# A change to a kernel

A Trainium2 kernel in raw Bass. Each change is traced through the code before it is run; then its result is given, and at the end why.

## The inputs

From the reference program:

~~~python
kernel_name = 'mk_vit_tower_cls_d1_tok_img256_r4_c111fc'
~~~

The reference program's inputs, by name, type and shape:

~~~text
x: float32 [128, 64, 64, 3]
cls_tok: float32 [1, 1, 64]
L0_tok_fc0_w: float32 [3, 32]
L0_tok_fc0_b: float32 [32]
L0_tok_ln0_g: float32 [32]
L0_tok_ln0_b: float32 [32]
L0_tok_w1r: float32 [4, 32, 32, 12, 12]
L0_tok_w1i: float32 [4, 32, 32, 12, 12]
L0_tok_w2r: float32 [4, 32, 32, 12, 12]
L0_tok_w2i: float32 [4, 32, 32, 12, 12]
L0_tok_conv_w: float32 [4, 32, 32]
L0_tok_conv_b: float32 [4, 32]
L0_tok_ln_g: float32 [4, 32]
L0_tok_ln_b: float32 [4, 32]
L0_tok_fc1_w: float32 [32, 128]
L0_tok_fc1_b: float32 [128]
L0_tok_fc2_w: float32 [128, 64]
L0_tok_fc2_b: float32 [64]
L0_tok_fc3_w: float32 [64, 1]
L0_tok_fc3_b: float32 [1]
L0_attn_W_xproj: float32 [64, 64]
L0_attn_W_xbproj: float32 [16, 64]
L0_attn_W_dt: float32 [64, 16]
L0_attn_b_dt: float32 [64]
L0_attn_A_log: float32 [64, 16]
L0_attn_D_skip: float32 [64]
L0_attn_W_out: float32 [64, 64]
L0_ffn_ln1_w: float32 [64]
L0_ffn_ln2_w: float32 [64]
L0_ffn_wq: float32 [64, 64]
L0_ffn_wk: float32 [32, 64]
L0_ffn_wv: float32 [32, 64]
L0_ffn_wo: float32 [64, 64]
L0_ffn_router_w: float32 [8, 64]
L0_ffn_w1: float32 [8, 170, 64]
L0_ffn_w2: float32 [8, 64, 170]
L0_ffn_w3: float32 [8, 170, 64]
~~~

## The kernel

This version passes the check below. Parts that the changes do not touch are left out, as marked.

~~~python
from collections import namedtuple
from contextlib import ExitStack
import concourse.bass as bass
import numpy as np
from concourse import mybir
F32 = mybir.dt.float32
ACT = mybir.ActivationFunctionType
ALU = mybir.AluOpType
AX = mybir.AxisListType
NI = 128
S = 64
C = 32
LAYERS = 4
NK = 13
NY = 12
T26 = 2 * NK
B24 = 2 * NY
PX = 2048
CH = 512
MODE = 4 * C
EPS = 1e-5
def constants():
    x = np.arange(S)
    ang = 2 * np.pi / S
    bx = np.zeros((S, NK, 2))
    by = np.zeros((S, NY, 2))
    for k in range(NK):
# ... lines 28 to 34 left out
    forward = bx.reshape(S, NK, 2).transpose(0, 2, 1).reshape(S, T26)
# ... lines 36 to 44 left out
    t["center"] = np.eye(C) - 1.0 / C
# ... lines 46 to 69 left out
    t["combine"] = m.reshape(128, 512)
    return {k: v.astype(np.float32) for k, v in t.items()}
def mixing_weights(w1r, w1i, w2r, w2i):
    out = np.zeros((w1r.shape[0], NY, 4, C, NK, C), np.float32)
# ... lines 74 to 77 left out
    return out.reshape(w1r.shape[0], NY, 4 * C, NK * C)
def build_tokenizer(nc, io, place, h0, debug=None):
    pairs = NI // 2
    halves = pairs // 2
    with ExitStack() as ctx:
        def sb(name, shape):
            return ctx.enter_context(nc.sbuf_tensor("sb_" + name, shape, F32))
        def sem(name):
            return ctx.enter_context(nc.semaphore(name))
        table = sb("table", [128, max(p[2] for p in place.values())])
        def const(name):
            r, a, b = place[name]
            return table[0:r, a:b]
        act_d = nc.dram_tensor("act_scratch", (pairs, 128, PX), F32).ap()
        x_d = nc.dram_tensor("spectrum_in", (NI, NY, 4 * C * NK), F32).ap()
# ... lines 93 to 100 left out
        conv_raw = sb("conv_raw", [C, C])
        conv_rep = sb("conv_rep", [C, 128])
        conv_col = sb("conv_col", [128, C])
        conv_block = sb("conv_block", [128, 128])
        bias_raw = sb("bias_raw", [C, 1])
        bias_cols = sb("bias_cols", [C, 128])
        ones = sb("ones", [128, 128])
        gain = sb("gain", [128, 1])
        shift = sb("shift", [128, 1])
# ... lines 110 to 132 left out
        f2_sb = [sb(f"f2_sb{p}", [112, 16 * T26]) for p in range(2)]
        dense1 = [sb(f"dense1_{p}", [128, CH]) for p in range(4)]
        dense2 = [sb(f"dense2_{p}", [128, CH]) for p in range(4)]
        head_rows = [sb(f"head_rows{h}", [128, CH]) for h in range(2)]
        w_raw = [sb(f"w_raw{p}", [128, NK * C]) for p in range(2)]
        w_sum = [sb(f"w_sum{p}", [128, NK]) for p in range(2)]
        w_cen = [sb(f"w_cen{p}", [128, NK * C]) for p in range(2)]
        w_mix = [sb(f"w_mix{p}", [128, NK * MODE]) for p in range(2)]
        x_in = [sb(f"x_in{p}", [NI, NK * MODE]) for p in range(2)]
        x_t = [sb(f"x_t{p}", [128, 4 * NI]) for p in range(2)]
        y_sb = [sb(f"y_sb{p}", [NI, NK * MODE]) for p in range(2)]
        H = [ctx.enter_context(nc.psum_tensor(f"H{j}", [128, CH], F32)) for j in range(4)]
        TC = ctx.enter_context(nc.psum_tensor("TC", [128, CH], F32))
        TP = ctx.enter_context(nc.psum_tensor("TP", [128, CH], F32))
        M = [ctx.enter_context(nc.psum_tensor(f"M{j}", [128, CH], F32)) for j in range(2)]
# ... lines 148 to 153 stand in the diff
        conv_pe = sem("conv_pe")
        ld = [sem(f"pixels_in{p}") for p in range(2)]
        zl = [sem(f"z_loaded{p}") for p in range(2)]
        st_a = [sem(f"act_stored{p}") for p in range(2)]
        st_x = [sem(f"f2_stored{p}") for p in range(2)]
        st_h = [sem(f"head_stored{p}") for p in range(2)]
        a_done = sem("stepA_done")
        v_ready = sem("v_ready")
        h_ready = sem("h_ready")
        sq_ready = sem("sq_ready")
        var_ready = sem("var_ready")
        rstd_ready = sem("rstd_ready")
        unit_ready = sem("unit_ready")
        tc_ready = sem("tc_ready")
        act_ready = sem("act_ready")
# ... lines 169 to 177 left out
        w_in = [sem(f"w_in{p}") for p in range(2)]
# ... lines 179 to 183 left out
        w_mix_s = sem("w_mixed")
# ... lines 185 to 191 left out
        fc2_act = sem("fc2_act")
        fc3_done = sem("fc3_done")
        fold_pe = sem("fold_pe")
        fold_set = sem("fold_set")
        head_ready = sem("head_ready")
        def at_least(eng, s, n):
            if not isinstance(n, int) or n > 0:
                eng.wait_ge(s, n)
        images = io["x"].rearrange("(n i) h w c -> n (i h) (w c)", i=2)
        y_view = y_d.rearrange("(n i) q f -> n q i f", i=2)
        heads = h0.rearrange("n x y -> (n x y)").rearrange("(n h w v f) -> n h v w f", h=2, w=4, v=2, f=CH)
        x_view = x_d.rearrange("(n i) y m -> n i y m", i=2)
        GROUPS = [(0, 4), (4, 4), (8, 4), (12, 1)]
        def sp_load(e, P, p, n, first):
            if first:
# ... lines 207 to 214 stand in the diff
        def sp_store_act(e, P, p, n):
            e.wait_ge(act_ready, 8 * P + 4 * p + 4)
            e.dma_start(act_d[n], act_out[p][:, :]).then_inc(st_a[p], 16)
        def sp_store_spectrum(e, P, p, n):
            e.wait_ge(f2_ready, 2 * P + p + 1)
            for i in range(2):
                e.dma_start(x_d[n * 2 + i].rearrange("y (b m) -> (y b) m", b=4),
                            f2_sb[p][64 * i:64 * i + 48, :]).then_inc(st_x[p], 16)
        def sp_store(e, P, p, n, last):
            if last:
                for half in range(2):
                    e.wait_ge(head_ready, 2 * n + half + 1)
                    for v in range(2):
                        e.dma_start(heads[n][half, v], head_rows[half][v:128:32, :]).then_inc(st_h[half], 16)
                return
            sp_store_act(e, P, p, n)
            sp_store_spectrum(e, P, p, n)
        PAIRS0 = LAYERS * pairs
        HEAD0 = 4 * PAIRS0
        def pe_first(e, P, p, front, back, back2):
            it = 2 * P + p
            g0 = 4 * it
            def images_turned():
# ... lines 238 to 240 left out
                for u in range(2):
                    e.transpose(M[u][0:96, 0:128], image_in[p][:, 96 * u:96 * u + 96],
                                const("ident")).then_inc(a_done, 1)
            def lift(c, q, j):
                at_least(e, unit_ready, c - 3)
                e.matmul(H[j][:, :], image_t[q][:, 128 * (j // 2):128 * (j // 2) + 128],
                         fc0_block[:, 512 * (j % 2):512 * (j % 2) + 512],
                         start=True, stop=True).then_inc(h_ready, 1)
            def to_channels(c, k):
                e.wait_ge(px_ready, c + 1)
                at_least(e, act_ready, c)
                for u in range(4):
                    mm = e.transpose(TC[:, 128 * u:128 * u + 128], act_px[k % 2][:, 128 * u:128 * u + 128],
                                     const("ident"))
                mm.then_inc(tc_ready, 1)
            def forward_x(k, pr):
                if k == 0:
                    at_least(e, gathered, 2 * pr)
                elif k == 2:
# ... lines 260 to 262 left out
                for h in range(2):
                    dst = TP[64 * h:64 * h + 52, :].rearrange("p (c y) -> p y c", y=32)[:, at:at + 16, :]
                    mm = e.matmul(dst, const("f1"), src[:, :, 16 * h:16 * h + 16], start=True, stop=True,
                                  skip_group_check=True)
                mm.then_inc(fx_done, 1)
            def turn(pr):
# ... lines 269 to 272 left out
                for u in range(2):
                    for b in range(4):
                        at = 128 * (4 * u + b)
                        mm = e.transpose(M[u][:, 128 * b:128 * b + 116], spread[0:116, at:at + 128],
                                         const("ident")[0:116, 0:116])
                    mm.then_inc(f1_done, 1)
            def forward_y(pr):
                e.wait_ge(f1_ready, 2 * pr + 2)
                for i in range(2):
                    src = f1_sb[:, :].rearrange("p (c i t) -> p c i t", c=16, i=2)[:, :, i, :]
                    mm = e.matmul(M[1][64 * i:64 * i + 48, 0:16 * T26], const("f2"), src, start=True, stop=True,
# ... lines 284 to 312 left out
        def act_first(e, P, p, front, back, back2):
            it = 2 * P + p
            g0 = 4 * it
            def squares(c, j):
                e.wait_ge(h_ready, c + 1)
                at_least(e, var_ready, c - 1)
                e.activation(square[j % 2][:, :].rearrange("p (y c) -> p y c", c=C + 1)[:, :, 0:C],
                             H[j][:, :].rearrange("p (y c) -> p y c", c=C), ACT.Square,
                             scale=float(C) ** -0.5).then_inc(sq_ready, 1)
            def gather(half, pr):
                e.wait_ge(fx_done, 4 * pr + 2 * half + 2)
                at_least(e, f1_done, 2 * pr)
                e.activation(spread[0:116, :].rearrange("p (c y) -> p c y", c=16)[:, :, 32 * half:32 * half + 32],
                             TP[0:116, :].rearrange("p (c y) -> p c y", c=16), ACT.Copy).then_inc(gathered, 1)
# ... lines 327 to 331 left out
            def spectrum(q, pr, stored):
                e.wait_ge(f2_done, pr + 1)
                at_least(e, st_x[q], stored)
                e.activation(f2_sb[q][:, :], M[1][0:112, 0:16 * T26], ACT.Copy).then_inc(f2_ready, 1)
            def channels_out(c, q, k):
                e.wait_ge(tc_ready, c + 1)
                if k == 0:
                    at_least(e, st_a[q], 16 * (P if p else P - 1))
# ... lines 340 to 368 left out
        def dve_first(e, P, p, front, back, back2):
# ... lines 370 to 375 left out
            def normal(c, k):
# ... lines 377 to 379 left out
                e.tensor_tensor(rows, H[k][:, :].rearrange("p (y c) -> p y c", c=C),
                                rstd[k][:, :].unsqueeze(2).to_broadcast([128, 16, C]), ALU.mult).then_inc(unit_ready, 1)
                e.wait_ge(unit_ready, c + 1)
                e.tensor_tensor(rows, rows, gain_row[:, :].unsqueeze(1).to_broadcast([128, 16, C]),
# ... lines 384 to 386 left out
                e.tensor_tensor(act_px[k % 2][:, :].rearrange("p (y c) -> p y c", c=C), rows,
                                shift_row[:, :].unsqueeze(1).to_broadcast([128, 16, C]), ALU.add).then_inc(px_ready, 1)
# ... lines 389 to 404 left out
        def pe_mid(e, P, p, front, back, back2, layer):
            it = 2 * P + p
            g0 = 4 * it
            def inverse_x(u):
                if u == 0:
                    e.wait_ge(zl[p], 32 * (P - halves + 1))
# ... lines 411 to 413 left out
                gb = const("gb").rearrange("q (h t n) -> q t h n", h=2, t=2)
# ... lines 415 to 420 left out
            def conv(j):
# ... lines 422 to 425 left out
                for u in range(4):
                    b = 4 * j + u
                    e.matmul(H[j][:, 128 * u:128 * u + 128], act_in[p][:, 128 * b:128 * b + 128],
                             conv_block[:, :], start=(u == 0), stop=False, skip_group_check=True)
            def inverse_y(j):
# ... lines 431 to 433 left out
                e.matmul(H[j][:, :], const("ga")[at:at + 52, :], v_sb[at:at + 52, CH * (j // 2):CH * (j // 2) + CH],
                         start=False, stop=True, skip_group_check=True).then_inc(h_ready, 1)
            def to_channels(c, q, k):
                e.wait_ge(px_ready, c + 1)
                at_least(e, act_ready, c)
                for u in range(4):
                    mm = e.transpose(TC[:, 128 * u:128 * u + 128], act_px[k % 2][:, 128 * u:128 * u + 128],
                                     const("ident"))
                mm.then_inc(tc_ready, 1)
            def forward_x(k, pr):
                if k == 0:
                    at_least(e, gathered, 2 * pr)
                elif k == 2:
# ... lines 447 to 449 left out
                for h in range(2):
                    dst = TP[64 * h:64 * h + 52, :].rearrange("p (c y) -> p y c", y=32)[:, at:at + 16, :]
                    mm = e.matmul(dst, const("f1"), src[:, :, 16 * h:16 * h + 16], start=True, stop=True,
                                  skip_group_check=True)
                mm.then_inc(fx_done, 1)
            def turn(pr):
# ... lines 456 to 459 left out
                for u in range(2):
                    for b in range(4):
                        at = 128 * (4 * u + b)
                        mm = e.transpose(M[u][:, 128 * b:128 * b + 116], spread[0:116, at:at + 128],
                                         const("ident")[0:116, 0:116])
                    mm.then_inc(f1_done, 1)
            def forward_y(pr):
                e.wait_ge(f1_ready, 2 * pr + 2)
                for i in range(2):
                    src = f1_sb[:, :].rearrange("p (c i t) -> p c i t", c=16, i=2)[:, :, i, :]
                    mm = e.matmul(M[1][64 * i:64 * i + 48, 0:16 * T26], const("f2"), src, start=True, stop=True,
# ... lines 471 to 506 left out
        def act_mid(e, P, p, front, back, back2):
# ... lines 508 to 510 left out
            def squares(j):
                e.wait_ge(h_ready, g0 + j + 1)
                at_least(e, var_ready, g0 + j - 1)
                e.activation(square[j % 2][:, :].rearrange("p (y c) -> p y c", c=C + 1)[:, :, 0:C],
                             H[j][:, :].rearrange("p (y c) -> p y c", c=C), ACT.Square,
# ... lines 516 to 520 left out
            def gather(half, pr):
                e.wait_ge(fx_done, 4 * pr + 2 * half + 2)
                at_least(e, f1_done, 2 * pr)
                e.activation(spread[0:116, :].rearrange("p (c y) -> p c y", c=16)[:, :, 32 * half:32 * half + 32],
                             TP[0:116, :].rearrange("p (c y) -> p c y", c=16), ACT.Copy).then_inc(gathered, 1)
# ... lines 526 to 530 left out
            def spectrum(q, pr, stored):
                e.wait_ge(f2_done, pr + 1)
                at_least(e, st_x[q], stored)
                e.activation(f2_sb[q][:, :], M[1][0:112, 0:16 * T26], ACT.Copy).then_inc(f2_ready, 1)
            def channels_out(c, q, k):
                e.wait_ge(tc_ready, c + 1)
                if k == 0:
                    at_least(e, st_a[q], 16 * (P if p else P - 1))
# ... lines 539 to 577 left out
        def dve_mid(e, P, p, front, back, back2):
# ... lines 579 to 584 left out
            def normal(c, k):
# ... lines 586 to 588 left out
                e.tensor_tensor(rows, H[k][:, :].rearrange("p (y c) -> p y c", c=C),
                                rstd[k][:, :].unsqueeze(2).to_broadcast([128, 16, C]), ALU.mult).then_inc(unit_ready, 1)
                e.wait_ge(unit_ready, c + 1)
                e.tensor_tensor(rows, rows, gain_row[:, :].unsqueeze(1).to_broadcast([128, 16, C]),
                                ALU.mult).then_inc(scaled, 1)
                e.wait_ge(scaled, c + 1)
                e.tensor_tensor(rows, rows, shift_row[:, :].unsqueeze(1).to_broadcast([128, 16, C]),
# ... lines 596 to 607 left out
        FC1 = (M[0], M[1], TP, H[3])
        def pe_last(e, P, p, front, back, back2, layer):
# ... lines 610 to 612 left out
            def inverse_x(u):
                if u == 0:
                    e.wait_ge(zl[p], 32 * (P - halves + 1))
# ... lines 616 to 618 left out
                gb = const("gb").rearrange("q (h t n) -> q t h n", h=2, t=2)
                for g in range(4):
                    z = z_in[p][:, 52 * (4 * u + g):52 * (4 * u + g) + 52]
                    for t in range(2):
                        mm = e.matmul(H[2][64 * t:64 * t + 52, 128 * g:128 * g + 128], z, gb[:, t], start=True,
                                      stop=True, skip_group_check=True)
                mm.then_inc(a_done, 1)
            def conv(j):
# ... lines 627 to 630 left out
                for u in range(4):
                    b = 4 * j + u
                    e.matmul(H[j % 2][:, 128 * u:128 * u + 128], act_in[p][:, 128 * b:128 * b + 128],
                             conv_block[:, :], start=(u == 0), stop=False, skip_group_check=True)
            def inverse_y(j):
# ... lines 636 to 638 left out
                e.matmul(H[j % 2][:, :], const("ga")[at:at + 52, :], v_sb[at:at + 52, CH * (j // 2):CH * (j // 2) + CH],
                         start=False, stop=True, skip_group_check=True).then_inc(h_ready, 1)
            def to_channels(c, k):
                e.wait_ge(unit_ready, c + 1)
                at_least(e, act_ready, c)
                for u in range(4):
                    mm = e.transpose(TC[:, 128 * u:128 * u + 128], unit[k % 2][:, 128 * u:128 * u + 128],
                                     const("ident"))
# ... lines 647 to 661 left out
            def dense3_of(c):
                e.wait_ge(fc2_act, 2 * (c - HEAD0) + 2)
                for w in range(4):
                    mm = e.matmul(H[2][32 * w:32 * w + 32, :], fc3_pad[:, :], dense2[w][:, :],
# ... lines 666 to 714 left out
        def act_last(e, P, p, front, back, back2):
            it = 2 * P + p
            g0 = 4 * it
            def intermediate(u):
                e.wait_ge(a_done, 2 * it + u + 1)
                v = v_sb[:, :].rearrange("r (y g c) -> r g y c", g=8, c=4)[:, 4 * u:4 * u + 4]
                e.activation(v, H[2][0:116, :].rearrange("r (g y c) -> r g y c", g=4, c=4),
                             ACT.Copy).then_inc(v_ready, 1)
            def squares(j):
                e.wait_ge(h_ready, g0 + j + 1)
                at_least(e, var_ready, g0 + j - 1)
                e.activation(square[j % 2][:, :].rearrange("p (y c) -> p y c", c=C + 1)[:, :, 0:C],
                             H[j % 2][:, :].rearrange("p (y c) -> p y c", c=C), ACT.Square,
# ... lines 728 to 761 left out
        def dve_last(e, P, p, front, back, back2):
# ... lines 763 to 769 left out
            def normal(c, k):
                e.wait_ge(rstd_ready, c + 1)
                at_least(e, tc_ready, c - 1)
                e.tensor_tensor(unit[k % 2][:, :].rearrange("p (y c) -> p y c", c=C),
                                H[k % 2][:, :].rearrange("p (y c) -> p y c", c=C),
                                rstd[k][:, :].unsqueeze(2).to_broadcast([128, 16, C]), ALU.mult).then_inc(unit_ready, 1)
# ... lines 776 to 778 left out
            def copy_heads(half, ago):
                e.wait_ge(fc3_done, 2 * (local - ago) + half + 1)
                at_least(e, st_h[half], 32 * (local - ago))
                e.tensor_scalar(head_rows[half][:, :], H[2][:, :], fc3_bias[:, 0:1], None,
# ... lines 783 to 811 left out
                e.tensor_tensor(rstd[j][:, :], var[j][:, :], minus_half[:, :], ALU.pow).then_inc(rstd_ready, 1)
        def since(eng, s, before, n):
            if not isinstance(n, int) or n > 0:
                eng.wait_ge(s, before + n)
        def sp_mix_load(e, m, p, layer):
            q, ky = 2 * m + p, 2 * m + p
            if not (isinstance(m, int) and m == 0):
                since(e, w_cen_s, NY * layer, q - 1)
                e.dma_start(w_raw[p][:, :], io["w_mix"][layer, ky]).then_inc(w_in[p], 16)
            since(e, xt_pe, 4 * NY * layer, 4 * (q - 1))
            e.dma_start(x_in[p][:, :], x_d[:, ky, :]).then_inc(x_inq[p], 16)
        def sp_mix_store(e, m, p, layer):
            ky = 2 * m + p
            e.wait_ge(y_s, 4 * NY * layer + 4 * ky + 4)
            e.dma_start(y_d.rearrange("n (y q) f -> n y q f", q=8)[:, ky], y_sb[p][:, :].rearrange("n (q f) -> n q f", q=8)).then_inc(y_out[p], 16)
# ... lines 827 to 836 stand in the diff
            zero = isinstance(m, int) and q == 0
            e.wait_ge(x_inq[p], 16 * (NY // 2 * layer + m + 1))
            xv = x_in[p][:, :].rearrange("n (m k) -> n m k", k=NK)
            def turn(s):
                k0, n = GROUPS[s]
                since(e, xt_s, 4 * q0, 4 * q + s - 1)
                for k in range(k0, k0 + n):
# ... lines 844 to 849 stand in the diff
                    turn(s + 1)
                e.wait_ge(xt_s, 4 * (q0 + q) + s + 1)
                e.wait_ge(w_mix_s, 4 * (q0 + q) + 4)
                since(e, y_s, 4 * q0, 4 * q + s - 1)
                for k in range(k0, k0 + n):
                    dc = zero and k == 0
                    mm = e.matmul(H[2 + s % 2][0:NI, 128 * (k - k0):128 * (k - k0) + 128],
                                  x_t[s % 2][:, NI * (k - k0):NI * (k - k0) + NI],
                                  w_mix[p][:, 128 * k:128 * k + 128], start=True, stop=not dc, skip_group_check=True)
                    if dc:
                        mm = e.matmul(H[2][0:NI, 0:2 * C], bias_cols[:, 0:NI], const("center_dc"),
                                      start=False, stop=True, skip_group_check=True)
                mm.then_inc(y_pe, 1)
                if more and s == 1:
                    pe_combine(e, m + p, 1 - p, layer)
        def act_mix(e, m, p, layer):
            q, q0 = 2 * m + p, NY * layer
            def turned(s):
                n = GROUPS[s][1]
                e.wait_ge(xt_pe, 4 * (q0 + q) + s + 1)
                since(e, y_pe, 4 * q0, 4 * q + s - 1)
                e.activation(x_t[s % 2][:, 0:NI * n], H[s % 2][:, 0:NI * n], ACT.Copy).then_inc(xt_s, 1)
            turned(0)
            for s, (k0, n) in enumerate(GROUPS):
                if s < 3:
                    turned(s + 1)
                e.wait_ge(y_pe, 4 * (q0 + q) + s + 1)
                if s == 0:
                    since(e, y_out[p], 16 * (NY // 2) * layer, 16 * m)
                e.activation(y_sb[p][:, :].rearrange("n (q k a) -> n k q a", k=NK, a=2)[:, k0:k0 + n],
                             H[2 + s % 2][0:NI, 0:128 * n].rearrange("n (k q a) -> n k q a", k=n, a=2),
                             ACT.Copy).then_inc(y_s, 1)
        def dve_center(e, m, p, layer):
            q, q0 = 2 * m + p, NY * layer
            e.wait_ge(w_in[p], 16 * (NY // 2 * layer + m + 1))
            raw = w_raw[p][:, :].rearrange("r (k o) -> r k o", o=C)
            e.tensor_reduce(w_sum[p][:, :], raw, AX.X, ALU.add).then_inc(w_sum_s, 1)
            e.wait_ge(w_sum_s, q0 + q + 1)
            since(e, combined, 4 * q0, 4 * (q - 1))
            e.scalar_tensor_tensor(out=w_cen[p][:, :].rearrange("r (k o) -> r k o", o=C),
                                   in0=w_sum[p][:, :].unsqueeze(2).to_broadcast([128, NK, C]), scalar=-1.0 / C,
# ... lines 891 to 930 stand in the diff
                step(m, 0, True, m > 0, m > 0)
                step(m, 1, True, True, m > 0)
            with fori(2, halves) as m:
                step(m, 0, True, True, True)
                step(m, 1, True, True, True)
            step(halves, 0, False, True, True)
            step(halves, 1, False, False, True)
        def whole_pass(fori, start, step):
            step(start, 0, True, False, False)
            step(start, 1, True, True, False)
            with fori(1, halves) as m:
                step(start + m, 0, True, True, True)
                step(start + m, 1, True, True, True)
            step(start + halves, 0, False, True, True)
        def last_pass(fori, step):
            start = LAYERS * halves
            step(start, 0, True, False, False)
            step(start, 1, True, True, False)
            with fori(1, halves) as m:
                step(start + m, 0, True, True, True)
                step(start + m, 1, True, True, True)
            step(start + halves, 0, False, True, True)
        block = ctx.enter_context(nc.Block())
        @block.sync
        def _(e):
            fori = e.Fori
            e.dma_start(table[:, :], io["tables"]).then_inc(table_in, 16)
            e.dma_start(fc0_rows[0:3, :], io["fc0_w"]).then_inc(param_in, 16)
            e.dma_start(fc0_rows[3:4, :], io["fc0_b"].unsqueeze(0)).then_inc(param_in, 16)
            e.wait_ge(set_up, 5)
            for g in range(4):
                e.dma_start(fc1_rep[32 * g:32 * g + 32, :], io["fc1_w"]).then_inc(param_in, 16)
            e.dma_start(fc1_bias[:, :], io["fc1_b"].unsqueeze(1)).then_inc(param_in, 16)
            e.dma_start(fc2_w[:, :], io["fc2_w"]).then_inc(param_in, 16)
            for g in range(2):
# ... lines 966 to 973 stand in the diff
                        sp_load(e, 0, p, p, True)
                    sp_load(e, 1, 0, 2, True)
                    with fori(0, halves - 2) as m:
                        sp_store_act(e, m, 0, 2 * m)
                        sp_load(e, m + 1, 1, 2 * m + 3, True)
                        sp_store_spectrum(e, m, 0, 2 * m)
                        sp_store_act(e, m, 1, 2 * m + 1)
                        sp_load(e, m + 2, 0, 2 * m + 4, True)
                        sp_store_spectrum(e, m, 1, 2 * m + 1)
                    sp_store_act(e, halves - 2, 0, 2 * halves - 4)
                    sp_load(e, halves - 1, 1, 2 * halves - 1, True)
                    sp_store_spectrum(e, halves - 2, 0, 2 * halves - 4)
# ... lines 986 to 992 stand in the diff
                for p in range(2):
                    sp_store(e, base + halves - 1, p, 2 * (halves - 1) + p, last)
            def sp_step(first, last, base, m):
                for p in range(2):
# ... lines 997 to 1004 stand in the diff
                        sp_mix_store(e, m, p, layer)
                for p in range(2):
# ... lines 1007 to 1019 stand in the diff
            layer_body(LAYERS - 1, True)
            for p in range(2):
                e.wait_ge(st_h[p], 32 * pairs)
        @block.tensor
        def _(e):
            fori = e.Fori
            e.wait_ge(table_in, 16)
            e.wait_ge(set_up, 5)
            for bank in (*M, TP):
                e.matmul(bank[:, :], zeros[:, 0:128], zeros[:, :], start=True, stop=True)
            e.matmul(TP[0:97, 0:C], const("rinp"), fc0_center[:, :], start=True, stop=True).then_inc(prep_pe, 1)
# ... lines 1031 to 1047 stand in the diff
                    for p in range(2):
                        pe_mix(e, m, p, layer, True)
                for p in range(2):
                    pe_mix(e, NY // 2 - 1, p, layer, p == 0)
                if last:
                    last_pass(fori, lambda *at: pe_last(e, *at, layer))
                else:
                    whole_pass(fori, halves * (layer + 1), lambda *at: pe_mid(e, *at, layer))
            with fori(0, LAYERS - 1) as layer:
                body(layer, False)
            body(LAYERS - 1, True)
        @block.scalar
# ... lines 1060 to 1066 stand in the diff
                for p in range(2):
                    act_mix(e, 0, p, layer)
# ... lines 1069 to 1077 stand in the diff
                    whole_pass(fori, halves * (layer + 1), lambda *at: act_mid(e, *at))
            with fori(0, LAYERS - 1) as layer:
                body(layer, False)
            body(LAYERS - 1, True)
        @block.vector
        def _(e):
            fori = e.Fori
            e.memset(fc3_pad[:, :], 0.0).then_inc(set_up, 1)
            e.memset(image_t[0][96:97, :], 1.0)
            e.memset(image_t[1][96:97, :], 1.0).then_inc(set_up, 1)
            e.memset(zeros[:, :], 0.0)
            for p in range(2):
                e.memset(square[p][:, :].rearrange("p (y c) -> p y c", c=C + 1)[:, :, C:C + 1], EPS)
            e.memset(ones[:, :], 1.0).then_inc(set_up, 1)
            e.memset(minus_half[:, :], -0.5)
            e.wait_ge(param_in, 32)
            e.tensor_reduce(fc0_mean[:, :], fc0_rows[:, :], AX.X, ALU.add).then_inc(set_up, 1)
            e.wait_ge(set_up, 4)
            e.scalar_tensor_tensor(out=fc0_center[:, :], in0=fc0_mean[:, 0:1].to_broadcast([4, C]), scalar=-1.0 / C,
                                   in1=fc0_rows[:, :], op0=ALU.mult, op1=ALU.add).then_inc(set_up, 1)
            e.wait_ge(prep_pe, 1)
            e.tensor_copy(fc0_rep[:, :], TP[0:97, 0:C]).then_inc(set_up, 1)
            e.wait_ge(set_up, 6)
# ... lines 1101 to 1112 stand in the diff
                def two_ky(m, more):
                    dve_center(e, m, 1, layer)
                    dve_mix(e, m, 0, layer)
                    if more:
                        dve_center(e, m + 1, 0, layer)
                    dve_mix(e, m, 1, layer)
                dve_center(e, 0, 0, layer)
                two_ky(0, True)
# ... lines 1121 to 1126 stand in the diff
                    whole_pass(fori, halves * (layer + 1), lambda *at: dve_mid(e, *at))
            with fori(0, LAYERS - 1) as layer:
                body(layer, False)
            body(LAYERS - 1, True)
        @block.gpsimd
        def _(e):
            fori = e.Fori
            e.wait_ge(set_up, 7)
            step = lambda P, p, front, *at: pool_step(e, P, p, front)
            first_pass(fori, step)
            with fori(0, LAYERS - 1) as layer:
                whole_pass(fori, halves * (layer + 1), step)
            last_pass(fori, step)
T = S + 1
D = S
NS = 16
# ... lines 1143 to 1232 left out
def build_block(nc, io, tplace, wplace, eplace, h0, out):
    groups = NI // GI
    with ExitStack() as ctx:
        def sb(name, shape):
            return ctx.enter_context(nc.sbuf_tensor("blk_" + name, shape, F32))
        def sem(name):
            return ctx.enter_context(nc.semaphore("b_" + name))
# ... lines 1240 to 1242 left out
        def const(name):
            r, a, b = tplace[name]
            return tables[0:r, a:b]
# ... lines 1246 to 1331 left out
        def wait(e, name, g, c=None):
            e.wait_ge(sig[name], PER[name] * g + (PER[name] if c is None else c))
# ... lines 1334 to 1355 left out
        def active(w):
            return (True, True, True) if not isinstance(w, int) else \
# ... lines 1358 to 1368 left out
        def _(e):
            e.dma_start(tables[:, :], io["block_tables"]).then_inc(loaded, 16)
            e.dma_start(weights[:, :], io["block_weights"]).then_inc(loaded, 16)
# ... lines 1372 to 1385 left out
            def window(w, scan, attn, moe, *after):
                gs, gx = w + 1, w - 1
                old = moe and not (isinstance(gx, int) and gx == 0)
                if old and not scan:
                    store(gx - 1)
                if scan:
# ... lines 1392 to 1404 left out
                    if isinstance(gs, int) and gs == 0:
                        e.dma_start(experts[:, :], io["expert_weights"]).then_inc(experts_in, 16)
                    if old:
                        e.wait_ge(stored, 16 * gx)
                    if not isinstance(gs, int) or gs < groups - 1:
# ... lines 1410 to 1416 left out
        def _(e):
# ... lines 1418 to 1420 left out
            e.matmul(B[2][:, 0:128], wt("wq"), const("rot"), start=True, stop=True)
            e.matmul(B[3][:, 0:128], wt("wk"), const("rot"), start=True, stop=True).then_inc(prep_pe, 1)
            e.wait_ge(prep, 12)
            def mean_of(bank, src):
                return e.matmul(B[bank][:, 0:TOK], const("mean"), src[:, :], start=True, stop=True)
# ... lines 1426 to 1432 left out
            def expert_slot(g, n):
                x, k = n // PARTS, n % PARTS
                if n == 0:
                    e.wait_ge(experts_in, 16)
                    wait(e, "residual", g)
                    e.matmul(B[4][:, 0:TOK], const("ident"), res[:, :], start=True, stop=False, skip_group_check=True)
# ... lines 1439 to 1457 left out
            def features_turned(g):
                wait(e, "feat", g)
                for q in range(Q):
                    mm = e.transpose(B[4][0:T, 128 * q:128 * q + 128], feat[:, T * q:T * q + T], const("ident"))
                mm.then_inc(sig["feat_turned"], 1)
            def scan_slot(g, n, attn):
                if n == SKIP_AT:
                    if attn is not None:
# ... lines 1466 to 1468 left out
                    e.matmul(B[7][:, 0:TOK], const("ident"), h_in[:, :], start=False, stop=False,
# ... lines 1470 to 1477 left out
            def attention_slot(g, n):
# ... lines 1479 to 1488 left out
                if TURN_AT <= n <= TURN_AT + GI:
                    m = n - TURN_AT
                    if m < GI:
# ... lines 1492 to 1495 left out
                        for h in range(NH):
                            mm = e.transpose(B[5][0:T, T * h:T * h + T],
                                             sc[:, T * (NH * m + h):T * (NH * m + h) + T], const("ident")[0:T, 0:T])
# ... lines 1499 to 1538 left out
            def window(w, scan, attn, moe, scan1, attn1, moe1):
                gs, ga, gx = w + 1, w, w - 1
                old = moe and not (isinstance(gx, int) and gx == 0)
# ... lines 1542 to 1566 left out
                if moe:
                    wait(e, "gate", gx)
                    for q in range(Q):
                        mm = e.transpose(B[3][0:2 * NE, T * q:T * q + T], lg[5][:, 2 * NE * q:2 * NE * (q + 1)],
                                         const("ident")[0:T, 0:T])
# ... lines 1572 to 1596 left out
        def _(e):
# ... lines 1598 to 1622 left out
            def window(w, scan, attn, moe, scan1, attn1, moe1):
                gs, ga, gx = w + 1, w, w - 1
                old = moe and not (isinstance(gx, int) and gx == 0)
# ... lines 1626 to 1709 left out
        def _(e):
# ... lines 1711 to 1714 left out
            for h in range(NH):
                e.tensor_scalar(wo_head[h][:, :], wt("wo"), const("head")[:, h:h + 1], None, ALU.mult).then_inc(prep, 1)
            e.wait_ge(prep_act, 1)
            e.tensor_scalar(neg_a[:, :], neg_a[:, :], -1.0, None, ALU.mult).then_inc(prep, 1)
            for x in range(NE):
                cp = e.tensor_copy(pick[:, 128 * x:128 * x + 128].rearrange("p (i d) -> p i d", i=2),
                                   const("ident")[0:2 * NE, 0:2 * NE].rearrange("p (i e) -> p i e", i=2)[:, :, x:x + 1]
                                   .to_broadcast([2 * NE, 2, D]))
            cp.then_inc(prep, 1)
            e.tensor_copy(by_token(h_in[:, :])[:, :, 0:1], wt("cls").unsqueeze(1).to_broadcast([128, Q, 1]))\
# ... lines 1725 to 1727 left out
            def over(ap):
                return ap.unsqueeze(2).to_broadcast([T, GI, NE])
# ... lines 1730 to 1755 left out
            def rope(g, k, dst):
                cos = const("cos").unsqueeze(1).to_broadcast([128, Q, T])
                sin = const("sin").unsqueeze(1).to_broadcast([128, Q, T])
# ... lines 1759 to 1765 left out
            def scan_slot(g, n, attn):
                if n in DRIVE_AT:
# ... lines 1768 to 1772 left out
                    e.tensor_tensor(rows, rows, du[:, :].unsqueeze(1).to_broadcast([128, NC, TOK]),
# ... lines 1774 to 1788 left out
                if n == H1_AT:
                    if attn is not None:
# ... lines 1791 to 1793 left out
            def attention_slot(g, n):
# ... lines 1795 to 1798 left out
                if n == 0:
                    for i in range(2):
                        e.tensor_scalar(q_image[i][:, :], qf[:, :], const("image")[:, i:i + 1], None, ALU.mult)\
                            .then_inc(sig["q_image"], 1)
                if n in KEYS_AT:
                    q = KEYS_AT.index(n)
                    wait(e, "rope", g)
                    e.tensor_tensor(kx[:, NH * T * q:NH * T * (q + 1)].rearrange("p (h t) -> p h t", t=T),
                                    kf[:, T * q:T * q + T].unsqueeze(1).to_broadcast([128, NH, T]),
                                    const("heads").unsqueeze(2).to_broadcast([128, NH, T]), ALU.mult)\
                        .then_inc(sig["kx"], 1)
                if MASK_AT <= n < MASK_AT + GI:
                    m = n - MASK_AT
                    wait(e, "scores", g, m + 1)
                    e.tensor_tensor(rows_v[:, NH * m:NH * m + NH, :],
                                    B[5 + m % 2][0:T, 0:NH * T].rearrange("t (h s) -> t h s", s=T),
                                    const("causal").unsqueeze(1).to_broadcast([T, NH, T]), ALU.add)\
                        .then_inc(sig["masked"], 1)
                if n in SHIFT_AT:
# ... lines 1818 to 1822 left out
                    e.tensor_tensor(rows_h, rows_h, peak_h.unsqueeze(2).to_broadcast([T, Q * NH, T]), ALU.subtract)\
# ... lines 1824 to 1832 left out
                if n in WEIGHT_AT:
# ... lines 1834 to 1836 left out
                    e.tensor_tensor(rows_h, rows_h, rc_h.unsqueeze(2).to_broadcast([T, Q * NH, T]), ALU.mult)\
# ... lines 1838 to 1853 left out
            def gate_steps(g):
# ... lines 1855 to 1859 left out
                order = const("order").unsqueeze(1).to_broadcast([T, GI, NE])
# ... lines 1861 to 1876 left out
                def first():
# ... lines 1878 to 1889 left out
                return shifted, probabilities, first, second
            def window(w, scan, attn, moe, scan1, attn1, moe1):
                gs, ga, gx = w + 1, w, w - 1
                shifted, probabilities, first, second = gate_steps(gx)
# ... lines 1894 to 1923 left out
                if moe:
                    probabilities()
                    first()
# ... lines 1927 to 1949 left out
        def _(e):
            def window(w, scan, attn, moe, *after):
# ... lines 1952 to 1963 left out
                def driven(k):
                    e.wait_ge(bb_in[k], 32 * (gs + 1))
                    rows = wide(rows_bb, k).rearrange("p (n t) -> p n t", t=TOK)
                    e.tensor_tensor(rows, rows, dub[:, :].unsqueeze(1).to_broadcast([128, NC, TOK]),
# ... lines 1968 to 1981 left out
_TOKENIZER = ['x', 'fc0_w', 'fc0_b', 'ln0_g', 'ln0_b', 'conv_w', 'conv_b', 'ln_g', 'ln_b', 'fc1_w', 'fc1_b',
              'fc2_w', 'fc2_b', 'fc3_w', 'fc3_b']
_OUTS = [((NI, T, D), 'float32')]
def build(nc, io, out, place, block_place, weight_place, expert_place):
    h0 = nc.dram_tensor("tokens", (NI, S, S), F32).ap()
    build_tokenizer(nc, io, place, h0)
    build_block(nc, io, block_place, weight_place, expert_place, h0, out)
def kernel(**inputs):
# ... lines 1990 to 1996 left out
    laid["w_mix"] = mixing_weights(*(a['L0_tok_' + name] for name in ('w1r', 'w1i', 'w2r', 'w2i')))
# ... lines 1998 to 2001 left out
    arrays, io = {}, {}
    for name, v in laid.items():
        v = _np.ascontiguousarray(v)
        arrays[f"in_{name}_dram"] = v
        io[name] = nc.dram_tensor(f"in_{name}_dram", v.shape, _mybir.dt.from_np(v.dtype), kind="ExternalInput").ap()
    outs = [nc.dram_tensor(f"out_{i}_dram", shape, _mybir.dt.from_np(_np.dtype(dtype)), kind="ExternalOutput").ap()
            for i, (shape, dtype) in enumerate(_OUTS)]
    build(nc, io, outs[0], place, block_place, weight_place, expert_place)
    r = _run(nc, [arrays], core_ids=[0])
    return r.results[0]["out_0_dram"]
~~~

## The check

Each version is built for the chip and then run in the instruction-level simulator with its race detector on. The run must end, and the outputs must be finite and agree with the reference within bounds. A version can fail by a data race, a semaphore race, a deadlock, NaN or inf, wrong values, a read of memory that it has not written, or a refusal by the build. The simulator fills memory that was never written with NaN and refuses most reads of bytes that still belong to an earlier tile.

## Change 1, to the kernel above

~~~diff
--- before.py
+++ after.py
@@ -148,6 +148,7 @@
         table_in = sem("table_in")
         param_in = sem("param_in")
         layer_in = sem("layer_in")
+        conv_in = sem("conv_in")
         set_up = sem("set_up")
         prep_pe = sem("prep_pe")
         conv_set = sem("conv_set")
@@ -207,8 +208,12 @@
                 at_least(e, a_done, 4 * P + 2 * p - 2)
                 e.dma_start(image_in[p][:, :], images[n]).then_inc(ld[p], 16)
                 return
+            sp_load_act(e, P, p, n)
+            sp_load_spectrum(e, p, n)
+        def sp_load_act(e, P, p, n):
             at_least(e, h_ready, 8 * P + 4 * p - 4)
             e.dma_start(act_in[p][:, :], act_d[n]).then_inc(ld[p], 16)
+        def sp_load_spectrum(e, p, n):
             for i in range(2):
                 e.dma_start(z_in[p][:, :].rearrange("q (g i m) -> q i g m", g=8, i=2)[:, i],
                             y_d[n * 2 + i].rearrange("q (g m) -> q g m", g=8)).then_inc(zl[p], 16)
@@ -827,10 +832,11 @@
         COMBINED = (TC, TP, M[0], M[1])
         def pe_combine(e, m, p, layer):
             q, q0 = 2 * m + p, NY * layer
+            banks = H if isinstance(m, int) and q == 0 else COMBINED
             e.wait_ge(w_cen_s, q0 + q + 1)
             for s in range(4):
                 since(e, w_mix_s, 4 * q0, 4 * (q - 1) + s + 1)
-                e.matmul(COMBINED[s][:, 0:NK * C], const("combine")[:, 128 * s:128 * s + 128], w_cen[p][:, :],
+                e.matmul(banks[s][:, 0:NK * C], const("combine")[:, 128 * s:128 * s + 128], w_cen[p][:, :],
                          start=True, stop=True).then_inc(combined, 1)
         def pe_mix(e, m, p, layer, more):
             q, q0 = 2 * m + p, NY * layer
@@ -844,6 +850,8 @@
                     mm = e.transpose(H[s % 2][:, NI * (k - k0):NI * (k - k0) + NI], xv[:, :, k],
                                      const("ident")[0:NI, 0:NI])
                 mm.then_inc(xt_pe, 1)
+            if zero:
+                e.wait_ge(w_mix_s, 4 * q0 + 4)
             turn(0)
             for s, (k0, n) in enumerate(GROUPS):
                 if s < 3:
@@ -891,40 +899,36 @@
                                    in1=raw, op0=ALU.mult, op1=ALU.add).then_inc(w_cen_s, 1)
         def dve_mix(e, m, p, layer):
             q, q0 = 2 * m + p, NY * layer
+            banks = H if isinstance(m, int) and q == 0 else COMBINED
             since(e, y_pe, 4 * q0, 4 * (q - 1))
             for s in range(4):
                 e.wait_ge(combined, 4 * (q0 + q) + s + 1)
                 a, b = s // 2, s % 2
                 e.tensor_copy(w_mix[p][:, :].rearrange("r (k b c g a) -> r k b g c a", k=NK, b=2, c=4, g=8)[:, :, b, :, :, a],
-                              COMBINED[s][:, 0:NK * C].rearrange("r (k g c) -> r k g c", g=8, c=4)).then_inc(w_mix_s, 1)
-        def sp_layer(e, n, layer, norm):
-            if layer is not None:
-                e.dma_start(conv_raw[:, :], io["conv_w"][layer]).then_inc(layer_in, 16)
-                e.dma_start(bias_raw[:, :], io["conv_b"][layer].unsqueeze(1)).then_inc(layer_in, 16)
+                              banks[s][:, 0:NK * C].rearrange("r (k g c) -> r k g c", g=8, c=4)).then_inc(w_mix_s, 1)
+        def sp_rows(e, norm):
             g, b = norm
-            for u in range(4):
-                if layer is not None and u < 2:
-                    e.wait_ge(st_a[u], 16 * halves * (layer + 1))
-                elif layer is not None:
-                    e.wait_ge(st_x[u - 2], 32 * halves * (layer + 1))
-                e.dma_start(gain[32 * u:32 * u + 32, :], g.unsqueeze(1)).then_inc(layer_in, 16)
-                e.dma_start(shift[32 * u:32 * u + 32, :], b.unsqueeze(1)).then_inc(layer_in, 16)
             e.dma_start(gain_row[:, :], g.partition_broadcast(128)).then_inc(layer_in, 16)
             e.dma_start(shift_row[:, :], b.partition_broadcast(128)).then_inc(layer_in, 16)
+        def sp_conv(e, layer):
+            e.dma_start(conv_raw[:, :], io["conv_w"][layer]).then_inc(conv_in, 16)
+            e.dma_start(bias_raw[:, :], io["conv_b"][layer].unsqueeze(1)).then_inc(conv_in, 16)
+            for p in range(2):
+                e.dma_start(w_raw[p][:, :], io["w_mix"][layer, p]).then_inc(w_in[p], 16)
         def dve_layer(e, n):
-            e.wait_ge(layer_in, 160 + 192 * (n + 1))
+            e.wait_ge(conv_in, 32 * (n + 1))
             e.tensor_copy(conv_rep[:, :].rearrange("o (g c) -> o g c", g=4),
                           conv_raw[:, :].unsqueeze(1).to_broadcast([C, 4, C])).then_inc(conv_set, 1)
             e.tensor_scalar(bias_cols[:, :], ones[0:C, :], bias_raw[:, 0:1], None, ALU.mult).then_inc(conv_set, 1)
             e.wait_ge(conv_pe, n + 1)
-            e.tensor_copy(conv_col[:, :], TP[:, 0:C]).then_inc(conv_set, 1)
+            e.tensor_copy(conv_col[:, :], H[0][:, 0:C]).then_inc(conv_set, 1)
             e.wait_ge(conv_set, 4 * n + 3)
             e.tensor_tensor(conv_block[:, :].rearrange("p (g o) -> p g o", g=4),
                             const("maskc").rearrange("p (g o) -> p g o", g=4),
                             conv_col[:, :].unsqueeze(1).to_broadcast([128, 4, C]), ALU.mult).then_inc(conv_set, 1)
         def pe_layer(e, n):
             e.wait_ge(conv_set, 4 * n + 2)
-            e.matmul(TP[:, 0:C], conv_rep[:, :], const("center"), start=True, stop=True).then_inc(conv_pe, 1)
+            e.matmul(H[0][:, 0:C], conv_rep[:, :], const("center"), start=True, stop=True).then_inc(conv_pe, 1)
             e.wait_ge(conv_set, 4 * n + 4)
         def first_pass(fori, step):
             for m in range(2):
@@ -966,8 +970,12 @@
                 e.dma_start(fc2_bias[64 * g:64 * g + 64, :], io["fc2_b"].unsqueeze(1)).then_inc(param_in, 16)
                 e.dma_start(fc3_pad[64 * g:64 * g + 64, g:g + 1], io["fc3_w"]).then_inc(param_in, 16)
             e.dma_start(fc3_bias[:, :], io["fc3_b"].partition_broadcast(128)).then_inc(param_in, 16)
-            sp_layer(e, 0, None, (io["ln0_g"], io["ln0_b"]))
-            def one_pass(first, last, start):
+            for u in range(4):
+                e.dma_start(gain[32 * u:32 * u + 32, :], io["ln_g"][LAYERS - 1].unsqueeze(1)).then_inc(param_in, 16)
+                e.dma_start(shift[32 * u:32 * u + 32, :], io["ln_b"][LAYERS - 1].unsqueeze(1)).then_inc(param_in, 16)
+            sp_rows(e, (io["ln0_g"], io["ln0_b"]))
+            sp_conv(e, 0)
+            def one_pass(first, last, start, layer=None):
                 base = start
                 if first:
                     for p in range(2):
@@ -986,7 +994,9 @@
                     sp_store(e, halves - 2, 1, 2 * halves - 3, False)
                 else:
                     for p in range(2):
-                        sp_load(e, base, p, p, False)
+                        sp_load_spectrum(e, p, p)
+                    if not last:
+                        sp_conv(e, layer + 1)
                     if halves > 1:
                         with fori(0, halves - 1) as m:
                             sp_step(first, last, base, m)
@@ -997,8 +1007,6 @@
                     sp_load(e, base + m + 1, p, 2 * (m + 1) + p, first)
                     sp_store(e, base + m, p, 2 * m + p, last)
             def mix(layer):
-                for p in range(2):
-                    sp_mix_load(e, 0, p, layer)
                 with fori(0, NY // 2 - 1) as m:
                     for p in range(2):
                         sp_mix_load(e, m + 1, p, layer)
@@ -1007,13 +1015,18 @@
                     sp_mix_store(e, NY // 2 - 1, p, layer)
             def layer_body(layer, last):
                 for p in range(2):
-                    e.dma_start(w_raw[p][:, :], io["w_mix"][layer, p]).then_inc(w_in[p], 16)
+                    e.wait_ge(st_x[p], 32 * halves * (layer + 1))
+                for p in range(2):
+                    sp_mix_load(e, 0, p, layer)
                 e.wait_ge(act_ready, 8 * halves * (layer + 1))
-                sp_layer(e, layer + 1, layer, (io["ln_g"][layer], io["ln_b"][layer]))
+                sp_rows(e, (io["ln_g"][layer], io["ln_b"][layer]))
+                for p in range(2):
+                    e.wait_ge(st_a[p], 16 * halves * (layer + 1))
+                    sp_load_act(e, halves * (layer + 1), p, p)
                 mix(layer)
                 for p in range(2):
                     e.wait_ge(y_out[p], 16 * (NY // 2) * (layer + 1))
-                one_pass(False, last, halves * (layer + 1))
+                one_pass(False, last, halves * (layer + 1), layer)
             one_pass(True, False, 0)
             with fori(0, LAYERS - 1) as layer:
                 layer_body(layer, False)
@@ -1031,17 +1044,15 @@
             e.wait_ge(set_up, 7)
             first_pass(fori, lambda *at: pe_first(e, *at))
             def body(layer, last):
-                e.wait_ge(h_ready, 8 * halves * (layer + 1))
                 e.wait_ge(unit_ready, 8 * halves * (layer + 1))
+                pe_layer(e, layer)
+                pe_combine(e, 0, 0, layer)
                 e.wait_ge(act_ready, 8 * halves * (layer + 1))
                 e.wait_ge(f2_ready, 2 * halves * (layer + 1))
-                pe_layer(e, layer)
                 if last:
-                    e.wait_ge(param_in, 16 * 13)
-                    e.wait_ge(layer_in, 160 + 192 * LAYERS)
+                    e.wait_ge(param_in, 16 * 21)
                     e.matmul(TC[:, 0:1], fc1_rep[0:C, :], shift[0:C, 0:1], start=True, stop=True).then_inc(fold_pe, 1)
                     e.wait_ge(fold_set, 2)
-                pe_combine(e, 0, 0, layer)
                 for p in range(2):
                     pe_mix(e, 0, p, layer, True)
                 with fori(1, NY // 2 - 1) as m:
@@ -1060,7 +1071,6 @@
         def _(e):
             fori = e.Fori
             e.preload_act_table_set("gelu_and_others")
-            e.wait_ge(layer_in, 160)
             e.wait_ge(set_up, 3)
             first_pass(fori, lambda *at: act_first(e, *at))
             def body(layer, last):
@@ -1069,9 +1079,8 @@
                 with fori(1, NY // 2) as m:
                     for p in range(2):
                         act_mix(e, m, p, layer)
-                e.wait_ge(layer_in, 160 + 192 * (layer + 1))
                 if last:
-                    e.wait_ge(param_in, 16 * 13)
+                    e.wait_ge(param_in, 16 * 21)
                     e.wait_ge(fold_set, 2)
                     last_pass(fori, lambda *at: act_last(e, *at))
                 else:
@@ -1101,12 +1110,12 @@
             e.tensor_tensor(fc0_block[:, :].rearrange("p (y c) -> p y c", c=C),
                             const("maski").unsqueeze(2).to_broadcast([97, 32, C]),
                             fc0_rep[:, :].unsqueeze(1).to_broadcast([97, 32, C]), ALU.mult).then_inc(set_up, 1)
-            e.wait_ge(layer_in, 160)
+            e.wait_ge(layer_in, 32)
             first_pass(fori, lambda *at: dve_first(e, *at))
             def body(layer, last):
                 dve_layer(e, layer)
                 if last:
-                    e.wait_ge(param_in, 16 * 13)
+                    e.wait_ge(param_in, 16 * 21)
                     e.tensor_scalar(fc1_scaled[:, :], fc1_rep[:, :], gain[:, 0:1], None, ALU.mult).then_inc(fold_set, 1)
                     e.wait_ge(fold_pe, 1)
                     e.tensor_tensor(fc1_shifted[:, :], TC[:, 0:1], fc1_bias[:, :], ALU.add).then_inc(fold_set, 1)
@@ -1121,6 +1130,7 @@
                 with fori(1, NY // 2 - 1) as m:
                     two_ky(m, True)
                 two_ky(NY // 2 - 1, False)
+                e.wait_ge(layer_in, 32 * (layer + 2))
                 if last:
                     last_pass(fori, lambda *at: dve_last(e, *at))
                 else:
~~~

### Trace

1. The diff, in order.
 - New semaphore `conv_in`.
 - `sp_load` splits into `sp_load_act` (`act_in`, `ld`) and `sp_load_spectrum` (`z_in`, `zl`).
 - `pe_combine` and `dve_mix` use banks `H[0..3]` for q == 0 in place of `COMBINED`.
 - `pe_mix` gains a wait on `w_mix_s` before `turn(0)` when `zero`.
 - `sp_layer` becomes `sp_rows` (`gain_row`, `shift_row`, `layer_in`) and `sp_conv` (`conv_raw`, `bias_raw`, `w_raw`). `dve_layer` waits on `conv_in`, and the conv product moves from `TP` to `H[0]`.
 - `gain` and `shift` columns load once on `param_in`, whose total goes from 13 to 21.
 - SP `one_pass`, `mix` and `layer_body` are reordered.
 - PE `body`: `pe_layer` and `pe_combine(e, 0, 0, layer)` move ahead of the `act_ready` and `f2_ready` waits and of the `last` fold.
 - ACT loses its `layer_in` waits; DVE waits 32, then `32 * (layer + 2)` after the mix.

2. Counts of `conv_in` and `w_in`. `sp_conv(e, 0)` gives 32, and `sp_conv(e, layer + 1)` in layers 0, 1 and 2 gives 64, 96 and 128. `dve_layer` waits 32, 64, 96 and 128. `w_in[p]` gets 16 from `sp_conv` and 5 × 16 from `sp_mix_load` with m = 1..5, so 96 a layer, matching `16 * (6 * layer + m + 1)`. These agree.

3. Can `sp_conv(e, layer + 1)` overwrite `w_raw` or `conv_raw` while DVE reads them? It follows `e.wait_ge(y_out[p], 16 * (NY // 2) * (layer + 1))`. Those stores waited on `y_s`, hence on `y_pe`, `w_mix_s`, `combined` and `w_cen_s` for all twelve ky. `dve_layer(layer)` is earlier still on DVE. Ordered.

4. Early loads in SP. For layer 0, `x_in[p]` reads `x_d` after `st_x[0]` and `st_x[1]` both reach 32 * 32 = 1024, the full total of the first pass, so every image row is there. `sp_load_act` with P = 32: `h_ready` >= 252 for p = 0 and 256 for p = 1, which covers the last `lift` of each parity (in later layers the same wait covers the last `conv`); `st_a[p]` >= 512 covers the DRAM stores it reads. The pass later calls only `sp_load_spectrum` for P = start, so `ld[p]` still gets one increment per step. This holds.

5. `gain_row` and `shift_row` are rewritten after `act_ready` reaches 256 for layer 0, past every `px_ready` and thus past every DVE reader in `normal`. `layer_in` is 32 at first and 64 after layer 0's rows; DVE waits 64 before that pass. `param_in`: 2 + 4 + 1 + 1 + 4 + 1 = 13, plus 8 for `gain` and `shift` = 21. The waits match.

6. Is `H` free when PE writes it early? `unit_ready` at 256 means DVE has read the last `H[k]` through the `rstd` multiply, and the `squares` reads by ACT precede `rstd`. `H[0][:, 0:C]` is copied by DVE to `conv_col`, and PE waits `conv_set` >= 4n + 4 before `pe_combine` writes `H[0]` again. `if zero: e.wait_ge(w_mix_s, 4 * q0 + 4)` keeps `turn(0)` off `H[0]` until all four copies are made. `conv_block` is overwritten only after `conv_pe`, whose matmul follows the earlier conv matmuls; the Trainium skill (TensorE: Matmul & The Clock Gate) says that matmuls complete in program order. Closed.

7. `COMBINED` for q = 1 is first written inside `pe_mix(e, 0, 0, layer, True)` at s == 1. The `act_ready` and `f2_ready` waits still stand before that call, so ACT's reads of `TC` and `M[1]` are over.

8. Each body on PE needs `pe_combine(e, 0, 0, layer)` to find `w_cen_s` >= `q0 + 1`. For layer 0, DVE runs `dve_layer(e, 0)`, skips the `last` branch, then `dve_center(e, 0, 0, layer)` gives `w_cen_s` = 1, while PE stands in `pe_combine` with `pe_layer` done. PE goes on. A middle layer, 1, waits for 13: twelve per layer (1 + 5 × 2 + 1) and one new. Also fine.

9. Does the last layer, 3, also resolve, given that the fold has its own handshake? DVE order in `body`:
 - `dve_layer(e, layer)`
 - `e.wait_ge(param_in, 16 * 21)`, then `fc1_scaled` with `fold_set` 1
 - `e.wait_ge(fold_pe, 1)`
 - `fc1_shifted` with `fold_set` 2
 - then `dve_center(e, 0, 0, layer)`.

 PE order after the change:
 - `e.wait_ge(unit_ready, ...)`, `pe_layer(e, layer)`
 - `pe_combine(e, 0, 0, layer)`, whose first line is `e.wait_ge(w_cen_s, q0 + q + 1)` = 36 + 0 + 1 = 37
 - `act_ready`, `f2_ready`
 - `if last:` the matmul on `TC` with `.then_inc(fold_pe, 1)`.

 `w_cen_s` stands at 36 after layers 0 to 2. Its only increment is in `dve_center`, and number 37 stands behind DVE's wait for `fold_pe`. The only `fold_pe` increment stands behind PE's wait for 37. Before the change the fold matmul came ahead of `pe_combine`, so the cycle did not exist.

10. Can another engine break the cycle? ACT increments neither semaphore; SP can only load `w_raw`, which `sp_conv(e, 3)` has already done; Pool's printed body only steps through passes that come before or after. Both counters stay at 36 and 0 on every schedule.

11. Weighing. The moved loads, the `H` banks and the counters close in steps 2 to 7, with no race found ahead of layer 3. The wait cycle between `w_cen_s` >= 37 and `fold_pe` >= 1 depends on no timing. The forecast is that three layers run and the simulator then stops, with PE and DVE waiting on each other at the start of the fourth.

Verdict before the run: it deadlocks (chance of passing: 2 in 100).

### Result

The version deadlocked.

~~~text
DeadlockException: Deadlock detected!
simulate(): machine quiescent with 42 timeline(s) still parked — deadlock:
  core 0 I-12044: parked on SemWait { wait: SyncWait { sync_type: semaphore, id: 143, ant_name: Some("w_centered"), wait_mode: sem_ge_reg, wait_value: None, wait_reg: Some("SP_tmp_520") }, receive_overhead_ns: 0 }
  core 0 I-2203: parked on SemWait { wait: SyncWait { sync_type: semaphore, id: 143, ant_name: Some("w_centered"), wait_mode: sem_ge_imm, wait_value: Some(37), wait_reg: None }, receive_overhead_ns: 29 }
  core 0 I-4208: parked on SemWait { wait: SyncWait { sync_type: semaphore, id: 146, ant_name: Some("xt_transposed"), wait_mode: sem_ge_imm, wait_value: Some(145), wait_reg: None }, receive_overhead_ns: 8 }
  core 0 I-5586: parked on SemWait { wait: SyncWait { sync_type: semaphore, id: 155, ant_name: Some("fold_pe"), wait_mode: sem_ge_imm, wait_value: Some(1), wait_reg: None }, receive_overhead_ns: 7 }
[cut]
~~~

## Trying a fix

Step 9 found this. In the cut message, I-2203 is PE's wait for `w_centered` at 37 and I-5586 DVE's for `fold_pe` at 1. Running `dve_center` before the fold supplies 37 and keeps `pe_combine` early, which reordering PE would delay.

~~~diff
--- before.py
+++ after.py
@@ -1115,4 +1115,5 @@
             def body(layer, last):
                 dve_layer(e, layer)
+                dve_center(e, 0, 0, layer)
                 if last:
                     e.wait_ge(param_in, 16 * 21)
@@ -1126,5 +1127,4 @@
                         dve_center(e, m + 1, 0, layer)
                     dve_mix(e, m, 1, layer)
-                dve_center(e, 0, 0, layer)
                 two_ky(0, True)
                 with fori(1, NY // 2 - 1) as m:
~~~

DVE now raises `w_cen_s` to 37 before waiting for `fold_pe`. Its `w_raw` load was issued by `sp_conv(e, 3)`, so PE can combine into `H` and reach the fold. The fold uses `TC` only, and PE waits for `fold_set` before `COMBINED` is reused. Each count is unchanged. The remaining risk is a race in the last layer's early loads or `H` reuse that the deadlock hid; steps 4 and 6 make that unlikely. Chance of passing: 90 in 100.

The patched version passed the check.

The passing run confirms that the wait cycle was the fault and showed no second one behind it; the patched version was not run on a chip. The patch cures the fault and gives up only the fold's place ahead of the first centring on VectorE. Another place to mend, not run here, is TensorE, with the fold and its `act_ready` wait ahead of `pe_combine`. "The fold uses `TC` only" holds for PSUM; it also reads `fc1_rep`, `shift`, `gain` and `fc1_bias` in SBUF.

## Why change 1 failed

The deciding rule comes from the code: each engine runs its queue in order, and the increment that each wait still lacks lies behind the other wait. Before the change the fold came ahead of `pe_combine` on TensorE, which protected these lines. A chip would hang too (not run); the Trainium skill's page on debugging hangs names an unsatisfiable set of semaphore waits as a cause.

The trace in hindsight. The forecast was right, and by the real cause. Step 9 decided it, and step 10 closed off the other engines. Step 1 leaves out two waits removed on TensorE: `e.wait_ge(h_ready, ...)` and the `layer_in` wait before the fold. The failing run confirms that the fault waits for the last layer; the pass of the patched version settles, for the simulator only, the early loads and `H` banks of steps 3 to 7. Step 6 rests partly on left-out lines for `squares` preceding `rstd`.

To carry over. When work that waits on another engine is moved ahead of a handshake with that engine, check on both queues that the increment it now needs does not stand behind the other engine's wait for the handshake. Where the handshake runs in one iteration only, trace that iteration.
